# A change to a kernel

A Trainium2 kernel in Tile for eight cores. Each change is traced through the code before it is run; then its result is given, and at the end why.

## The inputs

From the reference program:

~~~python
kernel_name = 'mk_audio_tower_d1_tok_audfeat512_r4_936d05'
~~~

The reference program's inputs, by name, type and shape, before any split over the cores:

~~~text
x: bfloat16 [64, 32, 250]
L0_tok_W_ve: bfloat16 [128, 32]
L0_tok_b_ve: bfloat16 [128]
L0_tok_W_lin: bfloat16 [128, 128]
L0_tok_b_lin: bfloat16 [128]
L0_attn_w_qkv: bfloat16 [384, 128]
L0_attn_w_out: bfloat16 [128, 128]
L0_attn_b_out: bfloat16 [128]
L0_ffn_attn_w: bfloat16 [128, 1]
L0_ffn_attn_b: bfloat16 [1]
L0_ffn_gate_w: bfloat16 [128, 8]
L0_ffn_gate_b: bfloat16 [8]
L0_ffn_w1: bfloat16 [8, 128, 512]
L0_ffn_b1: bfloat16 [8, 512]
L0_ffn_w2: bfloat16 [8, 512, 128]
L0_ffn_b2: bfloat16 [8, 128]
~~~

## The kernel

This version passes the check below.

~~~python
import math
from contextlib import ExitStack
import numpy as np
import ml_dtypes
import concourse.bass as bass
import concourse.tile as tile
from concourse import mybir
from concourse.libnrt import (
    PhysicalAddress,
    get_dma_mask_from_physical,
    logical_to_physical_core_id,
)
F32 = mybir.dt.float32
BF = mybir.dt.bfloat16
U32 = mybir.dt.uint32
ACTF = mybir.ActivationFunctionType
ALU = mybir.AluOpType
AX = mybir.AxisListType
T = 250
HT = 125
D = 128
NB = 8
NH = 8
NE = 8
ALPHA = 0.1
DECAY = -math.log(0.9)
EPS = 1e-5
LIMIT = 64.0
def input_shard_spec():
    return {"x": (("core_a", "core_b", "hbm"), None, None)}
def _smoothing():
    a = np.zeros((T, T))
    a[0, 0] = 1.0
    for t in range(1, T):
        a[t] = (1 - ALPHA) * a[t - 1]
        a[t, t] += ALPHA
    m = 0.5 * (a + a[::-1, ::-1])
    d = np.zeros((T, T))
    for t in range(1, T):
        d[t, t] = 1.0
        d[t, t - 1] = -1.0
    return m @ d
def _consts():
    p = np.arange(128)
    eye = np.eye(128)
    cen = eye - 1.0 / 128
    mdt = _smoothing().T
    md = np.zeros((128, 2, T))
    md[:HT] = mdt.reshape(2, HT, T).transpose(1, 0, 2)
    diag = np.zeros((128, HT))
    k = np.arange(HT)
    diag[:HT] = np.exp(DECAY * np.maximum(k[:, None] - k[None, :], 0))
    q = np.arange(T)
    fq = np.zeros((128, T))
    fk = np.zeros((128, T))
    for j in range(4):
        r = 32 * j + 16
        fq[r] = 1.0
        fk[r] = np.where(q < HT, -q, 0)
        fq[r + 1] = (q >= HT)
        fk[r + 1] = np.where(q >= HT, -q, 0)
        fq[r + 2] = np.where(q < HT, -q, 0)
        fk[r + 2] = (q >= HT)
        fk[r + 3] = 1.0
    row0 = np.zeros((128, T))
    row0[0] = 1.0
    oc = np.full((128, 2), 1.0 / 128)
    dadd = np.zeros((128, HT))
    dadd[:HT] = np.maximum(k[:, None] - k[None, :], 0)
    bm = (p[:, None] // 32 == p[None, :] // 32).astype(float)
    a = np.concatenate([eye, cen, md.reshape(128, 2 * T)], axis=1)
    b = np.concatenate([diag, p[:, None], fq, fk, row0, oc, dadd, np.zeros((128, 1)), bm], axis=1)
    return a.astype(ml_dtypes.bfloat16), b.astype(ml_dtypes.bfloat16)
def op(engine, dur, alloc=None, wait=(), sets=(), free=(), lag=0.0):
    return {engine: dur} if dur else engine, alloc, wait, sets, free, lag
class Scheduler:
    LAT = 0.2
    SELF = 0.13
    WINDOW = 0.05
    def __init__(self, slots):
        self.busy = {e: 0.0 for e in ("PE", "ACT", "DVE", "POOL", "SP")}
        self.events, self.tasks = {}, []
        self.slots = {s: (0.0, None) for s in slots}
        self.slot, self.slot_of, self.turn = None, {}, 0
    def take(self, kind, fallback):
        if self.slot is not None and self.slot[0] in kind:
            return self.slot
        self.turn += 1
        return fallback[self.turn % len(fallback)]
    def add(self, prio, gen):
        self._next([prio, len(self.tasks), gen, None, (0.0, None)])
    def _next(self, task):
        try:
            task[3] = next(task[2])
            if task not in self.tasks:
                self.tasks.append(task)
        except StopIteration:
            if task in self.tasks:
                self.tasks.remove(task)
    def _after(self, point, engine):
        t, e = point
        return t if e is None else t + (self.SELF if e == engine and e != "PE" else 0.0 if e == engine else self.LAT)
    def _start(self, task, engine, _):
        _, alloc, wait, _, _, _ = task[3]
        t = max(self.busy[engine], self._after(task[4], engine))
        for w in wait:
            if w not in self.events:
                return None
            t = max(t, self._after(self.events[w], engine))
        slot = None
        if alloc is not None:
            free = [(self._after(v, engine), k) for k, v in self.slots.items() if k[0] in alloc and v is not None]
            if not free:
                return None
            f, slot = min(free)
            t = max(t, f)
        return t, slot
    def run(self):
        while self.tasks:
            ready = []
            for task in self.tasks:
                for option in task[3][0].items():
                    st = self._start(task, *option)
                    if st is not None:
                        ready.append((st[0] + option[1], st[0], task, st[1], option))
            best = {}
            for r in ready:
                if id(r[2]) not in best or r[0] < best[id(r[2])][0]:
                    best[id(r[2])] = r
            ready = list(best.values())
            first = min(ready, key=lambda r: r[1])
            engine = first[4][0]
            _, t, task, slot, (engine, dur) = min(
                (r for r in ready if r[4][0] == engine and r[1] <= first[1] + self.WINDOW),
                key=lambda r: (r[2][0], r[1]),
            )
            _, _, _, sets, free, lag = task[3]
            self.engine = engine
            end = t + dur
            self.busy[engine] = end
            for name in sets:
                self.events[name] = (end + lag, engine)
            task[4] = (end, engine)
            if slot is not None:
                self.slots[slot] = None
            self.slot = slot
            self._next(task)
            self.slot = None
            for tl in free:
                self.slots[self.slot_of.pop(tl())] = (end, engine)
            yield
def kernel(tc, ins, outs):
    nc = tc.nc
    PE, DVE, ACT, POOL, SP = nc.tensor, nc.vector, nc.scalar, nc.gpsimd, nc.sync
    out = outs[0]
    ca_np, cb_np = _consts()
    ca_d = nc.inline_tensor(ca_np, name="const_a")
    cb_d = nc.inline_tensor(cb_np, name="const_b")
    with ExitStack() as st:
        cp = st.enter_context(tc.sbuf_pool(name="consts", bufs=1))
        wk = st.enter_context(tc.sbuf_pool(name="work", bufs=2))
        ps_sc = st.enter_context(tc.psum_pool(name="ps_sc", bufs=1))
        ps_o = st.enter_context(tc.psum_pool(name="ps_o", bufs=1))
        ps_m = st.enter_context(tc.psum_pool(name="ps_m", bufs=1))
        sch = Scheduler([("sc", 0), ("sc", 1), ("po", 0), ("m", 0), ("m", 1), ("m", 2)])
        psum_of = [("m", i) for i in range(3)]
        pools = {"sc": ps_sc, "po": ps_o, "m": ps_m}
        def mt(shape, dt, name, kinds=("m",)):
            slot = sch.take(kinds, psum_of)
            tl = pools[slot[0]].tile(shape, dt, name=name, tag="%s%d" % slot)
            sch.slot_of[name_of(tl)] = slot
            return tl
        def name_of(tl):
            return id(tl)
        def rel(tl):
            return lambda: name_of(tl)
        nc.scalar.preload_act_table_set("exp_and_others")
        x_sb = cp.tile([128, 2, T], BF, name="x_sb")
        SP.dma_start(out=x_sb[:], in_=ins["x"][:, :, :].rearrange("(g b) c t -> (b c) g t", g=2))
        ca = cp.tile([128, 256 + 2 * T], BF, name="ca")
        ACT.dma_start(out=ca[:], in_=ca_d[:, :])
        ident = ca[:, 0:128]
        cen = ca[:, 128:256]
        mdt = ca[:, 256:].rearrange("p (c t) -> p c t", c=2)
        wlin = cp.tile([128, 128], BF, name="wlin")
        ACT.dma_start(out=wlin[:], in_=ins["L0_tok_W_lin"][:, :])
        wve = cp.tile([128, 32], BF, name="wve")
        ACT.dma_start(out=wve[:], in_=ins["L0_tok_W_ve"][:, :])
        wqkv = cp.tile([128, 3, 128], BF, name="wqkv")
        SP.dma_start(out=wqkv[:], in_=ins["L0_attn_w_qkv"][:, :].rearrange("(i o) h -> o i h", i=3))
        cb = cp.tile([128, 126 + 3 * T + 2 + HT + 1 + 128], BF, name="cb")
        SP.dma_start(out=cb[:], in_=cb_d[:, :])
        ediag = cb[0:HT, 0:HT]
        fq = cb[:, 126:126 + T]
        fk = cb[:, 126 + T:126 + 2 * T]
        row0 = cb[:, 126 + 2 * T:126 + 3 * T]
        dadd = cb[0:HT, 126 + 3 * T + 2:126 + 3 * T + 2 + HT]
        bmask = cb[:, 126 + 3 * T + 3 + HT:]
        onec = cb[:, 126 + 3 * T:126 + 3 * T + 1]
        bcol = cp.tile([128, 3], BF, name="bcol")
        for i, nm in enumerate(["L0_tok_b_ve", "L0_tok_b_lin", "L0_attn_b_out"]):
            SP.dma_start(out=bcol[:, i:i + 1], in_=ins[nm][:].rearrange("(p o) -> p o", o=1))
        wout = cp.tile([128, 128], BF, name="wout")
        SP.dma_start(out=wout[:], in_=ins["L0_attn_w_out"][:, :])
        aw = cp.tile([128, 1], BF, name="aw")
        SP.dma_start(out=aw[:], in_=ins["L0_ffn_attn_w"][:, :])
        gw_b = cp.tile([128, NE], BF, name="gw_b")
        SP.dma_start(out=gw_b[:], in_=ins["L0_ffn_gate_w"][:, :])
        gb_b = cp.tile([128, NE], BF, name="gb_b")
        SP.dma_start(
            out=gb_b[:],
            in_=ins["L0_ffn_gate_b"][:].rearrange("(o e) -> o e", o=1).to_broadcast([128, NE]),
        )
        w2p = cp.tile([128, 4, 256], BF, name="w2p")
        POOL.memset(w2p[:], 0.0)
        wq_p = cp.tile([128, 8, 32], BF, name="wq_p")
        POOL.memset(wq_p[:], 0.0)
        wk_p = cp.tile([128, 8, 32], BF, name="wk_p")
        POOL.memset(wk_p[:], 0.0)
        brow = cp.tile([HT, 256], BF, name="brow")
        NQ = 4
        qpads, vaugs = [], []
        for i in range(NQ):
            qp = cp.tile([128, 2, 2, T], BF, name=f"qpad{i}")
            (POOL if i == 0 else DVE).memset(qp[:], 0.0)
            qpads.append(qp)
            va = cp.tile([HT, 2, NH, 17], BF, name=f"vaug{i}")
            POOL.memset(va[:, :, :, 16:17], 1.0)
            vaugs.append(va)
        gls = [cp.tile([HT, 2, 2, 9], BF, name=f"gl{i}") for i in range(4)]
        for gl in gls:
            POOL.memset(gl[:], 1.0)
        mhalf = cp.tile([HT, 4], F32, name="mhalf")
        POOL.memset(mhalf[:], -0.5)
        b1p = cp.tile([128, 512], BF, name="b1p")
        DVE.memset(b1p[:], 0.0)
        b2p = cp.tile([128, 128], BF, name="b2p")
        DVE.memset(b2p[:], 0.0)
        SP.dma_start(out=b1p[0:NE, :], in_=ins["L0_ffn_b1"][:, :])
        SP.dma_start(out=b2p[0:NE, :], in_=ins["L0_ffn_b2"][:, :])
        NH_BUF = 3
        hbufs = []
        for i in range(NH_BUF):
            hb = cp.tile([128, 4, 256], BF, name=f"hbuf{i}")
            POOL.memset(hb[:, :, T:256], 0.0)
            hbufs.append(hb)
        fqb = cp.tile([128, NB, 2, T], BF, name="fqb")
        POOL.tensor_copy(fqb[:].rearrange("p b g t -> p (b g) t"), fq.unsqueeze(1).to_broadcast([128, 2 * NB, T]))
        w1s = [cp.tile([128, 512], BF, name=f"w1s{i}") for i in range(2 * NB)]
        w2s = [cp.tile([128, 4, 128], BF, name=f"w2s{i}") for i in range(2 * NB)]
        xT_ps = mt([HT, 2, 2, 128], BF, "xT_ps")
        for g in range(2):
            for c in range(2):
                PE.transpose(xT_ps[:, c, g, :], x_sb[:, g, c * HT:(c + 1) * HT], ident)
        xT = cp.tile([HT, 2, 2, 128], BF, name="xT")
        ACT.copy(xT[:], xT_ps[:])
        for i, dst in enumerate([wq_p, wk_p]):
            t_ps = mt([128, 128], F32, "wt_ps")
            PE.matmul(t_ps[:], lhsT=wqkv[:, i, :], rhs=ident, start=True, stop=True)
            DVE.tensor_copy(dst[:, :, 0:16], t_ps[:].rearrange("p (h d) -> p h d", h=8))
        wl_ps = mt([128, 256], F32, "wl_ps")
        PE.matmul(wl_ps[:], lhsT=wlin[:], rhs=ca[:, 0:256], start=True, stop=True)
        wl = cp.tile([128, 256], BF, name="wl")
        DVE.tensor_copy(wl[:], wl_ps[:])
        wve4 = cp.tile([128, 4, 32], BF, name="wve4")
        DVE.tensor_copy(wve4[:], wve[:].unsqueeze(1).to_broadcast([128, 4, 32]))
        xs_ps = mt([128, 2, T], F32, "xs_ps")
        for g in range(2):
            for c in range(2):
                PE.matmul(
                    xs_ps[:, g, :], lhsT=xT[:, c, g, :], rhs=mdt[0:HT, c, :],
                    start=(g == 0 and c == 0), stop=(c == 1), skip_group_check=True,
                )
        xs = cp.tile([128, 2, T], BF, name="xs")
        ACT.copy(xs[:], xs_ps[:])
        w2_ps = mt([128, 256], F32, "w2_ps")
        PE.matmul(w2_ps[:], lhsT=wve4[:].rearrange("p a b -> p (a b)"), rhs=wl[:], start=True, stop=True)
        for s in range(4):
            if s < 2:
                DVE.tensor_copy(w2p[32 * s:32 * s + 32, s, :], w2_ps[32 * s:32 * s + 32, :])
            else:
                ACT.copy(w2p[32 * s:32 * s + 32, s, :], w2_ps[32 * s:32 * s + 32, :])
        def prep_bias():
            bt_ps = mt([128, 4], F32, "bt_ps")
            PE.matmul(bt_ps[:, 0:1], lhsT=wl[:, 0:128], rhs=bcol[:, 0:1], start=True, stop=False, skip_group_check=True)
            PE.matmul(bt_ps[:, 0:1], lhsT=ident, rhs=bcol[:, 1:2], start=False, stop=True, skip_group_check=True)
            PE.matmul(bt_ps[:, 1:2], lhsT=wl[:, 0:128], rhs=bcol[:, 0:1], start=False, stop=False, skip_group_check=True)
            PE.matmul(bt_ps[:, 1:2], lhsT=ident, rhs=bcol[:, 1:2], start=False, stop=False, skip_group_check=True)
            PE.matmul(bt_ps[:, 1:2], lhsT=ident, rhs=bcol[:, 2:3], start=False, stop=True, skip_group_check=True)
            DVE.tensor_copy(btok[:], bt_ps[:, 0:2])
            bc_ps = mt([128, 2], F32, "bc_ps")
            PE.matmul(bc_ps[:], lhsT=cen, rhs=btok[:], start=True, stop=True)
            DVE.tensor_copy(bc[:], bc_ps[:])
        btok = cp.tile([128, 2], BF, name="btok")
        bc = cp.tile([128, 2], F32, name="bc")
        def prep_v():
            t_ps = mt([128, 128], F32, "wt_ps")
            PE.matmul(t_ps[:], lhsT=wqkv[:, 2, :], rhs=ident, start=True, stop=True)
            DVE.tensor_copy(wv[:], t_ps[:])
        def prep_rest():
            yield op("PE", 0.15, alloc="m")
            wo_ps = mt([128, 256], F32, "wo_ps")
            PE.matmul(wo_ps[:], lhsT=wout[:], rhs=ca[:, 0:256], start=True, stop=True)
            yield op("DVE", 0.33, free=[rel(wo_ps)])
            DVE.tensor_copy(wo[:], wo_ps[:])
            yield op("PE", 0.1, alloc="m")
            br_ps = mt([HT, 128], F32, "br_ps")
            PE.matmul(br_ps[:], lhsT=btok[:, 1:2].to_broadcast([128, HT]), rhs=ident, start=True, stop=True)
            yield op("DVE", 0.4, free=[rel(br_ps)])
            DVE.tensor_copy(brow[:].rearrange("p (j o) -> p j o", j=2), br_ps[:].unsqueeze(1).to_broadcast([HT, 2, 128]))
            yield op("POOL", 0.5, sets=["rest"])
            POOL.tensor_copy(awb[:], aw[:].to_broadcast([128, 128]))
            POOL.tensor_copy(gaw[:, 0:NE], gw_b[:])
            POOL.tensor_copy(gaw[:, NE:NE + 1], aw[:])
            POOL.tensor_copy(gb[:], gb_b[:])
            POOL.tensor_copy(iota[:], cb[:, 125:126])
        wv = cp.tile([128, 128], BF, name="wv")
        wo = cp.tile([128, 256], BF, name="wo")
        awb = cp.tile([128, 128], BF, name="awb")
        gaw = cp.tile([128, NE + 1], BF, name="gaw")
        gb = cp.tile([128, NE], F32, name="gb")
        iota = cp.tile([128, 1], F32, name="iota")
        def layernorm(src_ps, bias_col, dst, own='', sets=()):
            yield op("ACT", 0.56, free=[rel(src_ps)])
            hc = wk.tile([128, 2, T], BF, name="hc", tag="hc" + own, bufs=2 if own else 5)
            ACT.activation(hc[:], src_ps[:, :, :], ACTF.Identity, bias=bias_col)
            yield op("DVE", 0.33)
            sq = wk.tile([128, 2, T], BF, name="sq", tag="sq" + own, bufs=2 if own else 4)
            DVE.tensor_tensor(out=sq[:], in0=hc[:], in1=hc[:], op=ALU.mult)
            yield op("PE", 0.2, alloc="m")
            var_ps = mt([HT, 4], F32, "var_ps")
            for i in range(2):
                for c in range(2):
                    PE.matmul(
                        var_ps[:, 2 * i + c:2 * i + c + 1], lhsT=sq[:, i, c * HT:(c + 1) * HT],
                        rhs=onec, start=(i == 0 and c == 0), stop=True, skip_group_check=True,
                    )
            yield op("DVE", 0.07, free=[rel(var_ps)])
            var = wk.tile([HT, 4], F32, name="var", tag="var" + own, bufs=4)
            DVE.tensor_scalar(out=var[:], in0=var_ps[:], scalar1=EPS, scalar2=None, op0=ALU.add)
            yield op("POOL", 0.98)
            rs = wk.tile([HT, 4], BF, name="rs", tag="rs" + own, bufs=4)
            POOL.tensor_tensor(out=rs[:], in0=var[:], in1=mhalf[:], op=ALU.pow)
            yield op("PE", 0.26, alloc="m")
            rb_ps = mt([128, 2, T], F32, "rb_ps")
            for i in range(2):
                for c in range(2):
                    PE.matmul(
                        rb_ps[:, i, c * HT:(c + 1) * HT],
                        lhsT=rs[:, 2 * i + c:2 * i + c + 1].to_broadcast([HT, 128]),
                        rhs=ident[0:HT, 0:HT], start=(i == 0 and c == 0), stop=True, skip_group_check=True,
                    )
            yield op("DVE", 0.59, free=[rel(rb_ps)], sets=sets)
            DVE.tensor_tensor(out=dst[:], in0=hc[:], in1=rb_ps[:, :, :], op=ALU.mult)
        flag = cp.tile([1, 1], U32, name="flag")
        def guard_check():
            gm = []
            for w_p in (wq_p, wk_p):
                g_ps = mt([128, 2, 128], F32, "gm_ps")
                for g in range(2):
                    w = w_p[:, 4 * g:4 * g + 4, :].rearrange("p a b -> p (a b)")
                    PE.matmul(g_ps[:, g, :], lhsT=w, rhs=w, start=(g == 0), stop=True, skip_group_check=True)
                g_sb = wk.tile([128, 2, 128], BF, name="gm", tag="gm")
                DVE.tensor_tensor(out=g_sb[:], in0=g_ps[:], in1=bmask.unsqueeze(1).to_broadcast([128, 2, 128]), op=ALU.mult)
                gm.append(g_sb)
            yield 1
            bs = []
            for x, y in ((0, 1), (1, 0)):
                b_ps = mt([128, 2, 128], F32, "gb_ps")
                for g in range(2):
                    PE.matmul(b_ps[:, g, :], lhsT=gm[x][:, g, :], rhs=gm[y][:, g, :],
                              start=(g == 0), stop=True, skip_group_check=True)
                b_sb = wk.tile([128, 2, 128], BF, name="gB", tag="gB")
                ACT.copy(b_sb[:], b_ps[:])
                bs.append(b_sb)
            yield 1
            b2_ps = []
            for x, y in ((1, 0), (0, 1)):
                b_ps = mt([128, 2, 128], F32, "gb2_ps")
                for g in range(2):
                    PE.matmul(b_ps[:, g, :], lhsT=bs[x][:, g, :], rhs=bs[y][:, g, :],
                              start=(g == 0), stop=True, skip_group_check=True)
                b2_ps.append(b_ps)
            b2 = wk.tile([128, 2, 128], F32, name="gB2", tag="gB2", bufs=1)
            ACT.copy(b2[:], b2_ps[0][:])
            yield 1
            rows = wk.tile([128, 2], F32, name="rows", tag="rows", bufs=1)
            prod = wk.tile([128, 2, 128], F32, name="prod", tag="prod", bufs=1)
            for g in range(2):
                DVE.scalar_tensor_tensor(out=prod[:, g, :], in0=b2[:, g, :], scalar=1.0, in1=b2_ps[1][:, g, :],
                                         op0=ALU.mult, op1=ALU.mult, accum_out=rows[:, g:g + 1])
            hm = wk.tile([128, 4], F32, name="hm", tag="hm", bufs=1)
            DVE.tensor_copy(hm[:], bmask[:, 0::32])
            yield 1
            tr_ps = mt([1, 2, 4], F32, "tr_ps")
            for g in range(2):
                PE.matmul(tr_ps[:, g, :], lhsT=rows[:, g:g + 1], rhs=hm[:], start=(g == 0), stop=True, skip_group_check=True)
            yield 1
            ok = wk.tile([1, 8], F32, name="ok", tag="ok", bufs=1)
            DVE.tensor_scalar(out=ok[:], in0=tr_ps[:].rearrange("p g h -> p (g h)"), scalar1=(4.0 * LIMIT / D) ** 8,
                              scalar2=None, op0=ALU.is_le)
            okm = wk.tile([1, 1], F32, name="okm", tag="okm", bufs=1)
            DVE.tensor_reduce(out=okm[:], in_=ok[:], axis=AX.X, op=ALU.min)
            DVE.tensor_scalar(out=flag[:], in0=okm[:], scalar1=-1.0, scalar2=1.0, op0=ALU.mult, op1=ALU.add)
        def true_row_max():
            nonlocal psum_of
            psum_of = [("sc", i) for i in range(2)]
            mm = cp.tile([HT, 2, 2, 4, 32], BF, name="mm")
            DVE.memset(mm[:], 0.0)
            with tc.For_i(0, 4, 1) as i:
                h_ps = mt([128, 2, T], F32, "h_ps")
                for a in range(2):
                    PE.matmul(h_ps[:, a, :], lhsT=w2p[:, bass.ds(i, 1), 128:256].rearrange("p s o -> p (s o)"),
                              rhs=xs[:, a, :], start=(a == 0), stop=True, skip_group_check=True)
                nx = wk.tile([128, 2, T], BF, name="nx", tag="nx", bufs=1)
                for _ in layernorm(h_ps, bc[:, 0:1], nx, 'x'):
                    pass
                for a in range(2):
                    q_ps = mt([128, 2, T], F32, "q_ps")
                    k_ps = mt([128, 2, T], F32, "k_ps")
                    for g in range(2):
                        PE.matmul(q_ps[:, g, :], lhsT=wq_p[:, 4 * g:4 * g + 4, :].rearrange("p a b -> p (a b)"),
                                  rhs=nx[:, a, :], start=(g == 0), stop=True, skip_group_check=True)
                        PE.matmul(k_ps[:, g, :], lhsT=wk_p[:, 4 * g:4 * g + 4, :].rearrange("p a b -> p (a b)"),
                                  rhs=nx[:, a, :], start=(g == 0), stop=True, skip_group_check=True)
                    qx = wk.tile([128, 2, T], BF, name="qx", tag="qx", bufs=1)
                    DVE.scalar_tensor_tensor(
                        out=qx[:], in0=q_ps[:], scalar=1.0 / (4.0 * DECAY),
                        in1=fq.unsqueeze(1).to_broadcast([128, 2, T]), op0=ALU.mult, op1=ALU.add,
                    )
                    kx = wk.tile([128, 2, T], BF, name="kx", tag="kx", bufs=1)
                    DVE.tensor_tensor(out=kx[:], in0=k_ps[:], in1=fk.unsqueeze(1).to_broadcast([128, 2, T]), op=ALU.add)
                    qp = qpads[0]
                    for j in range(4):
                        DVE.tensor_copy(qp[32 * j:32 * j + 32, :, j % 2, :], qx[32 * j:32 * j + 32, :, :])
                    for g in range(2):
                        for j in range(4):
                            for c in range(2):
                                e_ps = mt([HT, T], F32, "e_ps")
                                rows = slice(64 * (j // 2), 64 * (j // 2) + 64)
                                PE.matmul(e_ps[:], lhsT=qp[rows, g, j % 2, c * HT:(c + 1) * HT], rhs=kx[rows, g, :],
                                          start=True, stop=False, skip_group_check=True)
                                PE.matmul(e_ps[:, c * HT:(c + 1) * HT], lhsT=dadd, rhs=ident[0:HT, 0:HT],
                                          start=False, stop=True, skip_group_check=True)
                                DVE.tensor_reduce(out=mm[:, c, g, j, 19:20], in_=e_ps[:], axis=AX.X, op=ALU.max, negate=True)
                    f_ps = mt([128, 2, T], F32, "f_ps")
                    for g in range(2):
                        for c in range(2):
                            PE.matmul(f_ps[:, g, c * HT:(c + 1) * HT], lhsT=mm[:, c, g].rearrange("p a b -> p (a b)"),
                                      rhs=ident[0:HT, 0:HT], start=(g == 0 and c == 0), stop=True, skip_group_check=True)
                    DVE.tensor_tensor(
                        out=fqb[:, bass.ds(i + 4 * a, 1), :, :].rearrange("p b g t -> p (b g) t"), in0=f_ps[:],
                        in1=fq.unsqueeze(1).to_broadcast([128, 2, T]), op=ALU.add,
                    )
            psum_of = [("m", i) for i in range(3)]
        n1 = [cp.tile([128, 2, T], BF, name=f"n1_{p}") for p in range(NB // 2)]
        n2 = [cp.tile([128, 2, T], BF, name=f"n2_{p}") for p in range(NB // 2)]
        attnT = [cp.tile([128, T], BF, name=f"attnT{b}") for b in range(NB)]
        oh = cp.tile([128, 2, NB], BF, name="oh")
        b1c = cp.tile([128, 4, 2 * NB], F32, name="b1c")
        gts = cp.tile([128, NB, 2], F32, name="gts")
        idx = cp.tile([128, NB, 8], U32, name="idx")
        def stage_ln1(p):
            yield op("PE", 0.26, alloc="m")
            h_ps = mt([128, 2, T], F32, "h_ps")
            for i in range(2):
                b = 2 * p + i
                PE.matmul(
                    h_ps[:, i, :], lhsT=w2p[:, b % 4, 128:256], rhs=xs[:, b // 4, :],
                    start=(i == 0), stop=True, skip_group_check=True,
                )
            yield from layernorm(h_ps, bc[:, 0:1], n1[p], sets=[("n1", p)])
        q_of, k_of = {}, {}
        def stage_q(b):
            nT = n1[b // 2][:, b % 2, :]
            yield op("PE", 0.26, alloc="m", wait=[("n1", b // 2)] + [("pv", 4 * (b - NQ) + 3)] * (b >= NQ))
            q_ps = mt([128, 2, T], F32, "q_ps")
            for g in range(2):
                PE.matmul(
                    q_ps[:, g, :], lhsT=wq_p[:, 4 * g:4 * g + 4, :].rearrange("p a b -> p (a b)"), rhs=nT,
                    start=(g == 0), stop=True, skip_group_check=True,
                )
            yield op("DVE", 0.59, free=[rel(q_ps)])
            q_sb = wk.tile([128, 2, T], BF, name="q_sb", tag="q_sb", bufs=4)
            DVE.scalar_tensor_tensor(
                out=q_sb[:], in0=q_ps[:], scalar=1.0 / (4.0 * DECAY),
                in1=fqb[:, b, :, :], op0=ALU.mult, op1=ALU.add,
            )
            qp = qpads[b % NQ]
            q_of[b] = qp
            for j in range(4):
                yield op("POOL", 0.54, sets=[("q", b)] if j == 3 else ())
                if b == 0 and j % 2:
                    ACT.copy(qp[32 * j:32 * j + 32, :, j % 2, :], q_sb[32 * j:32 * j + 32, :, :])
                else:
                    POOL.tensor_copy(qp[32 * j:32 * j + 32, :, j % 2, :], q_sb[32 * j:32 * j + 32, :, :])
        def stage_k(b):
            nT = n1[b // 2][:, b % 2, :]
            yield op("PE", 0.26, alloc="m", wait=[("n1", b // 2)] + [("pv", 4 * (b - NQ) + 3)] * (b >= NQ))
            k_ps = mt([128, 2, T], F32, "k_ps")
            for g in range(2):
                PE.matmul(
                    k_ps[:, g, :], lhsT=wk_p[:, 4 * g:4 * g + 4, :].rearrange("p a b -> p (a b)"), rhs=nT,
                    start=(g == 0), stop=True, skip_group_check=True,
                )
            yield op("DVE", 0.59, free=[rel(k_ps)], sets=[("k", b)])
            k_sb = wk.tile([128, 2, T], BF, name="k_sb", tag="k_sb", bufs=5)
            DVE.tensor_tensor(
                out=k_sb[:], in0=k_ps[:], in1=fk.unsqueeze(1).to_broadcast([128, 2, T]), op=ALU.add
            )
            k_of[b] = k_sb
        def stage_v(b):
            nT = n1[b // 2][:, b % 2, :]
            va = vaugs[b % NQ]
            yield op("PE", 0.13, alloc="m", wait=[("n1", b // 2)] + [("pv", 4 * (b - NQ) + 3)] * (b >= NQ))
            v_ps = mt([HT, 2, 128], F32, "v_ps")
            for c in range(2):
                PE.matmul(
                    v_ps[:, c, :], lhsT=nT[:, c * HT:(c + 1) * HT], rhs=wv[:],
                    start=(c == 0), stop=True, skip_group_check=True,
                )
            yield op("DVE", 0.33, free=[rel(v_ps)], sets=[("v", b)])
            DVE.tensor_copy(va[:, :, :, 0:16], v_ps[:].rearrange("p c (h d) -> p c h d", h=8))
        outs_ps = {}
        def attention(t):
            b, c, g = t // 4, t // 2 % 2, t % 2
            yield op("PE", 0.4, alloc=("sc",),
                     wait=[("q", b), ("k", b)] + [("score", t - 1)] * (t > 0), sets=[("score", t)])
            qp, k_sb, va = q_of[b], k_of[b], vaugs[b % NQ]
            sc = mt([128, 2, 512], F32, "sc", ("sc",))
            for jj in range(2):
                rows = slice(64 * jj, 64 * jj + 64)
                PE.matmul(
                    sc[0:HT, jj, 0:500], lhsT=k_sb[rows, g, c * HT:(c + 1) * HT],
                    rhs=qp[rows, g, :, :].rearrange("p a t -> p (a t)"),
                    start=True, stop=True, skip_group_check=True,
                )
            yield op("ACT", 0.884, free=[rel(sc)], wait=[("exp", t - 1)] * (t > 0), sets=[("exp", t)])
            pt = wk.tile([HT, 4, T], BF, name="pt", tag="pt", bufs=8)
            ACT.activation(
                pt[:].rearrange("p (a j) t -> p a (j t)", a=2), sc[0:HT, :, 0:500], ACTF.Exp, scale=DECAY
            )
            yield op({"DVE": 0.33, "POOL": 0.65}, None)
            (DVE if sch.engine == "DVE" else POOL).tensor_tensor(
                out=pt[:, :, c * HT:(c + 1) * HT], in0=pt[:, :, c * HT:(c + 1) * HT],
                in1=ediag.unsqueeze(1).to_broadcast([HT, 4, HT]), op=ALU.mult,
            )
            yield op("PE", 0.21, alloc=("po",) if t % 4 == 0 else None, wait=[("v", b)] + [("pv", t - 1)] * (t > 0),
                     sets=[("pv", t)])
            if t % 4 == 0:
                outs_ps[b] = mt([128, 2, NH, 17], F32, "po", ("po",))
            po = outs_ps[b]
            for j in range(4):
                h = 4 * g + j
                for qc in range(2):
                    PE.matmul(
                        po[:, qc, h, :], lhsT=pt[:, j, 122 * qc:122 * qc + 128], rhs=va[:, c, h, :],
                        start=(c == 0 and g == 0 and j == 0 and qc == 0), stop=(c == 1),
                        skip_group_check=True,
                    )
        def attn_out(b):
            yield op("DVE", 0.165, wait=[("pv", 4 * b + 3)])
            po = outs_ps.pop(b)
            rec = wk.tile([128, 2, NH], F32, name="rec", tag="rec", bufs=3)
            DVE.reciprocal(rec[:], po[:, :, :, 16])
            yield op("DVE", 0.335, free=[rel(po)])
            a_sb = wk.tile([128, 2, NH, 16], BF, name="a_sb", tag="a_sb", bufs=3)
            DVE.tensor_tensor(
                out=a_sb[:], in0=po[:, :, :, 0:16], in1=rec[:].unsqueeze(3).to_broadcast([128, 2, NH, 16]),
                op=ALU.mult,
            )
            yield op("PE", 0.13, alloc="m")
            at_ps = mt([128, 2, 128], BF, "at_ps")
            for qc in range(2):
                PE.transpose(at_ps[:, qc, :], a_sb[:, qc].rearrange("p h d -> p (h d)"), ident)
            yield op("DVE", 0.26, free=[rel(at_ps)], sets=[("at", b)])
            DVE.tensor_copy(attnT[b][:, 0:HT], at_ps[:, 0, 0:HT])
            DVE.tensor_copy(attnT[b][:, HT:T], at_ps[:, 1, 3:128])
        loaded = [False] * (NB // 2)
        mxs = {}
        def stage_max(p):
            yield op("PE", 0.26, alloc="m", wait=[("n2", p)])
            s_ps = mt([128, 2, T], F32, "s_ps")
            PE.matmul(s_ps[:].rearrange("p a t -> p (a t)"), lhsT=awb[:],
                      rhs=n2[p][:].rearrange("p a t -> p (a t)"), start=True, stop=True)
            yield op("DVE", 0.585, free=[rel(s_ps)], sets=[("mx", p)])
            mx_s = wk.tile([128, 2], F32, name="mx_s", tag="mx_s", bufs=4)
            DVE.tensor_reduce(out=mx_s[:], in_=s_ps[:], axis=AX.X, op=ALU.max)
            mxs[p] = mx_s
        def stage_post(p):
            yield op("PE", 0.52, alloc="m", wait=[("at", 2 * p), ("at", 2 * p + 1), "rest"])
            r_ps = mt([128, 2, T], F32, "r_ps")
            for i in range(2):
                b = 2 * p + i
                PE.matmul(r_ps[:, i, :], lhsT=w2p[:, b % 4, 128:256], rhs=xs[:, b // 4, :],
                          start=(i == 0), stop=False, skip_group_check=True)
                PE.matmul(r_ps[:, i, :], lhsT=wo[:, 128:256], rhs=attnT[b][:],
                          start=False, stop=True, skip_group_check=True)
            yield from layernorm(r_ps, bc[:, 1:2], n2[p], sets=[("n2", p)])
            yield op("PE", 0.2, alloc="m")
            gs_ps = mt([HT, 2, 2, 9], F32, "gs_ps")
            for i in range(2):
                for c in range(2):
                    PE.matmul(gs_ps[:, i, c, :], lhsT=n2[p][:, i, c * HT:(c + 1) * HT], rhs=gaw[:],
                              start=(i == 0 and c == 0), stop=True, skip_group_check=True)
            yield op("DVE", 0.1)
            g_sb = gls[p]
            DVE.tensor_copy(g_sb[:, :, :, 0:8], gs_ps[:, :, :, 0:8])
            yield op("DVE", 0.07, wait=[("mx", p)], free=[rel(gs_ps)])
            sd = wk.tile([HT, 2, 2], F32, name="sd", tag="sd", bufs=4)
            DVE.tensor_tensor(out=sd[:], in0=gs_ps[:, :, :, 8],
                              in1=mxs[p][0:HT, :].unsqueeze(2).to_broadcast([HT, 2, 2]), op=ALU.subtract)
            e = wk.tile([HT, 4], BF, name="e", tag="e", bufs=4)
            yield from small_exp(e[:], sd[:].rearrange("p i c -> p (i c)"), HT, 4, p < NEXP, ())
            yield op("PE", 0.25, alloc="m")
            lg_ps = mt([128, 2, 9], F32, "lg_ps")
            for i in range(2):
                for c in range(2):
                    PE.matmul(lg_ps[:, i, :], lhsT=e[:, 2 * i + c:2 * i + c + 1].to_broadcast([HT, 128]),
                              rhs=g_sb[:, i, c, :], start=(i == 0 and c == 0), stop=(c == 1), skip_group_check=True)
            n, b0 = 2, 2 * p
            yield op("DVE", 0.08)
            rse = wk.tile([128, 2, 1], F32, name="rse", tag="rse", bufs=4)
            DVE.reciprocal(rse[:], lg_ps[:, :, 8:9])
            yield op("DVE", 0.28, free=[rel(lg_ps)])
            lg = wk.tile([128, n, NE], F32, name="lg", tag="lg", bufs=4)
            for i in range(2):
                DVE.scalar_tensor_tensor(out=lg[:, i, :], in0=lg_ps[:, i, 0:8], scalar=rse[:, i, :], in1=gb[:],
                                         op0=ALU.mult, op1=ALU.add)
            yield op("DVE", 0.16)
            mx = wk.tile([128, n, 8], F32, name="mx", tag=f"mx{n}", bufs=4)
            bs = [b0, b0 + 1]
            for i, b in enumerate(bs):
                DVE.max(mx[:, i, :], lg[:, i, :])
            yield op("DVE", 0.16, sets=[("idx", p)])
            for i, b in enumerate(bs):
                DVE.max_index(idx[:, b, :], mx[:, i, :], lg[:, i, :])
            sch.add(20 + 2 * p, loads(p))
            df = wk.tile([128, n * 8], F32, name="df", tag=f"df{n}", bufs=4)
            yield op("DVE", 0.08)
            DVE.tensor_tensor(out=df[:].rearrange("p (a e) -> p a e", a=n), in0=mx[:],
                              in1=mx[:, :, 0:1].to_broadcast([128, n, 8]), op=ALU.subtract)
            sch.add(29, stage_hot(p))
            ex = wk.tile([128, n, 8], F32, name="ex", tag=f"ex{n}", bufs=4)
            yield from small_exp(ex[:].rearrange("p a e -> p (a e)"), df[:], 128, n * 8, p < NEXP, [("ex", p)])
            yield op("DVE", 0.16)
            z = wk.tile([128, n], F32, name="z", tag=f"z{n}", bufs=4)
            DVE.tensor_reduce(out=z[:], in_=ex[:], axis=AX.X, op=ALU.add)
            z2 = wk.tile([128, n], F32, name="z2", tag=f"z2{n}", bufs=4)
            DVE.tensor_tensor(out=z2[:], in0=ex[:, :, 0], in1=ex[:, :, 1], op=ALU.add)
            yield op("DVE", 0.07)
            z3 = wk.tile([128, n], F32, name="z3", tag=f"z3{n}", bufs=4)
            DVE.scalar_tensor_tensor(out=z3[:], in0=z[:], scalar=1e-9, in1=z2[:], op0=ALU.mult, op1=ALU.add)
            yield op("DVE", 0.08)
            rz = wk.tile([128, n], F32, name="rz", tag=f"rz{n}", bufs=4)
            DVE.reciprocal(rz[:], z3[:])
            yield op("DVE", 0.08, sets=[("gts", p)])
            DVE.tensor_tensor(out=gts[:, b0:b0 + n, :], in0=ex[:, :, 0:2],
                              in1=rz[:].unsqueeze(2).to_broadcast([128, n, 2]), op=ALU.mult)
        def loads(p):
            for b in (2 * p, 2 * p + 1):
                for k in range(2):
                    yield op("SP", 1.3, wait=[("idx", p)], sets=[("w", b, k)], lag=2.2)
                    ex_id = SP.value_load(idx[0:1, b, k:k + 1], min_val=0, max_val=NE - 1)
                    SP.dma_start(
                        out=w1s[2 * b + k][:],
                        in_=ins["L0_ffn_w1"][bass.ds(ex_id, 1), :, :].rearrange("e d h -> d (e h)"),
                    )
                    SP.dma_start(
                        out=w2s[2 * b + k][:],
                        in_=ins["L0_ffn_w2"][bass.ds(ex_id, 1), :, :].rearrange("e (p c) o -> p (e c) o", c=4),
                    )
            loaded[p] = True
        def stage_hot(p):
            n, b0 = 2, 2 * p
            yield op("DVE", 0.07, wait=[("idx", p)])
            idf = wk.tile([128, n, 2], F32, name="idf", tag=f"idf{n}", bufs=4)
            DVE.tensor_copy(idf[:], idx[:, b0:b0 + n, 0:2])
            yield op("DVE", 0.13, sets=[("oh", p)])
            DVE.tensor_scalar(out=oh[:, :, b0:b0 + n].rearrange("p k b -> p b k"), in0=idf[:], scalar1=iota[:],
                              scalar2=None, op0=ALU.is_equal)
            yield op("PE", 0.1, alloc="m")
            bs_ps = mt([128, 4, 2, n], F32, "bs_ps")
            for c in range(4):
                PE.matmul(bs_ps[:, c].rearrange("p k b -> p (k b)"), lhsT=b1p[:, c::4],
                          rhs=oh[:, :, b0:b0 + n], start=(c == 0), stop=True, skip_group_check=True)
            yield op("DVE", 0.08, free=[rel(bs_ps)], sets=[("b1", p)])
            DVE.tensor_copy(b1c[:].rearrange("p c (k b) -> p c k b", k=2)[:, :, :, b0:b0 + n], bs_ps[:])
        NEXP = 2
        def small_exp(dst, src, m, n, direct, sets):
            yield op("ACT", 0.1, sets=sets)
            if direct:
                ACT.activation(dst, src, ACTF.Exp)
                return
            th = wk.tile([m, n], F32, name="th", tag=f"th{n}", bufs=4)
            ACT.activation(th[:], src, ACTF.Tanh, scale=0.5)
            yield op("DVE", 0.07)
            den = wk.tile([m, n], F32, name="den", tag=f"den{n}", bufs=4)
            DVE.tensor_scalar(out=den[:], in0=th[:], scalar1=-1.0, scalar2=1.0, op0=ALU.mult, op1=ALU.add)
            yield op("DVE", 0.17 if n > 4 else 0.1)
            rden = wk.tile([m, n], F32, name="rden", tag=f"rden{n}", bufs=4)
            DVE.reciprocal(rden[:], den[:])
            yield op("DVE", 0.08)
            DVE.scalar_tensor_tensor(out=dst, in0=th[:], scalar=1.0, in1=rden[:], op0=ALU.add, op1=ALU.mult)
        ys = {}
        def ffn(u):
            b, k = u // 2, u % 2
            p = b // 2
            nT = n2[p][:, b % 2, :]
            w1k = w1s[2 * b + k]
            yield op("PE", 1.03 if k == 0 and b < 4 else 0.52, alloc=("sc",), wait=[("n2", p), ("w", b, k), ("oh", p), ("score", 4 * NB - 1)]
                     + [("hid", u - 1)] * (u > 0), sets=[("hid", u)])
            h_ps = mt([128, 2, 512], F32, "h_ps", ("sc",))
            on_pe = k == 0 and b < 4
            for c in range(4):
                o = h_ps[:, c // 2, (c % 2) * T:(c % 2) * T + T]
                PE.matmul(o, lhsT=w1k[:, c::4], rhs=nT, start=(c % 2 == 0), stop=not on_pe, skip_group_check=True)
                if on_pe:
                    PE.matmul(o, lhsT=b1p[:, c::4], rhs=oh[:, 0, b:b + 1].to_broadcast([128, T]),
                              start=False, stop=True, skip_group_check=True)
            h_sb = hbufs[u % NH_BUF]
            before = [("exp", 4 * NB - 1)] + [("ex", q) for q in range(NEXP)] + [("gelu", u - 1)] * (u > 0) + [("out", u - NH_BUF)] * (u >= NH_BUF)
            if on_pe:
                yield op("ACT", 0.93, wait=before, sets=[("gelu", u)], free=[rel(h_ps)])
                ACT.activation(
                    h_sb[:, :, 0:T].rearrange("p (a j) t -> p a j t", a=2),
                    h_ps[:, :, 0:500].rearrange("p a (j t) -> p a j t", j=2), ACTF.Gelu,
                )
            elif k == 0:
                yield op("DVE", 1.1, wait=[("b1", p)], free=[rel(h_ps)])
                hb = wk.tile([128, 4, T], BF, name="hb", tag="hb")
                DVE.tensor_tensor(
                    out=hb[:].rearrange("p (a j) t -> p a j t", a=2),
                    in0=h_ps[:, :, 0:500].rearrange("p a (j t) -> p a j t", j=2),
                    in1=b1c[:, :, b].rearrange("p (a j) -> p a j", a=2).unsqueeze(3).to_broadcast([128, 2, 2, T]),
                    op=ALU.add,
                )
                yield op("ACT", 0.93, wait=before, sets=[("gelu", u)])
                ACT.activation(h_sb[:, :, 0:T], hb[:], ACTF.Gelu)
            else:
                yield op("ACT", 1.41, wait=before + [("b1", p)], free=[rel(h_ps)], sets=[("gelu", u)])
                for c in range(4):
                    ACT.activation(h_sb[:, c, 0:T], h_ps[:, c // 2, (c % 2) * T:(c % 2) * T + T], ACTF.Gelu,
                                   bias=b1c[:, c, NB + b:NB + b + 1])
        def ffn_out(u):
            b, k = u // 2, u % 2
            h_sb = hbufs[u % NH_BUF]
            yield op("PE", 0.7, alloc=("po", "m") if k == 0 else None, wait=[("gelu", u)] + [("out", u - 1)] * (u > 0),
                     sets=[("out", u)])
            if k == 0:
                ys[b] = mt([128, 2, 2, 128], F32, "y_ps", ("po", "m"))
            y_ps = ys[b]
            for j in range(2):
                for c in range(4):
                    PE.matmul(
                        y_ps[:, k, j, :], lhsT=h_sb[:, c, j::2], rhs=w2s[2 * b + k][:, c, :],
                        start=(k == 0 and c == 0 and j == 0), stop=False, skip_group_check=True,
                    )
                PE.matmul(y_ps[:, k, j, :], lhsT=oh[:, k, b:b + 1].to_broadcast([128, 128]), rhs=b2p[:],
                          start=False, stop=True, skip_group_check=True)
        def combine(b):
            p = b // 2
            yield op("ACT", 0.48, wait=[("out", 2 * b + 1)], free=[lambda: name_of(ys[b])], sets=[("eo", b)])
            y_ps = ys[b]
            eo = wk.tile([HT, 2, 256], BF, name="eo", tag="eo")
            ACT.activation(eo[:], y_ps[0:HT].rearrange("p k j o -> p k (j o)"), ACTF.Gelu)
            yield op("POOL", 0.5, wait=[("gts", p)])
            eb = wk.tile([HT, 256], F32, name="eb", tag="eb")
            POOL.tensor_scalar(out=eb[:], in0=eo[:, 0, :], scalar1=gts[0:HT, b, 0:1], scalar2=None, op0=ALU.mult)
            yield op("POOL", 0.5)
            POOL.tensor_tensor(out=eb[:], in0=eb[:], in1=brow[:], op=ALU.add)
            yield op("DVE", 0.4, wait=[("res", b)], free=[lambda: name_of(res[b])])
            acc = wk.tile([HT, 256], F32, name="acc", tag="acc")
            DVE.scalar_tensor_tensor(
                out=acc[:], in0=eo[:, 1, :], scalar=gts[0:HT, b, 1:2], in1=res[b][:].rearrange("p j o -> p (j o)"),
                op0=ALU.mult, op1=ALU.add,
            )
            yield op("DVE", 0.34)
            r = round_of(b)
            DVE.tensor_tensor(out=o_sb[r][:, b - R0[r], :], in0=eb[:], in1=acc[:], op=ALU.add)
            if b == R0[r] + RN[r] - 1:
                send(tc, cc, r, o_sb, gath)
                pending.append(r)
        res = {}
        def residual(b):
            yield op("PE", 0.27, alloc="m", wait=[("out", 2 * b + 1)], sets=[("res", b)])
            r_ps = mt([HT, 2, 128], F32, "r1_ps")
            for j in range(2):
                PE.matmul(r_ps[:, j, :], lhsT=xs[:, b // 4, j::2], rhs=w2p[:, b % 4, 0:128],
                          start=(j == 0), stop=False, skip_group_check=True)
                PE.matmul(r_ps[:, j, :], lhsT=attnT[b][:, j::2], rhs=wo[:, 0:128],
                          start=False, stop=True, skip_group_check=True)
            res[b] = r_ps
        RN = [2, 2, 1, 1, 1, 1]
        R0 = [sum(RN[:r]) for r in range(len(RN))]
        o_sb = [cp.tile([HT, n, 256], BF, name=f"o_sb{r}") for r, n in enumerate(RN)]
        gath = [cp.tile([HT, 8, n, 256], BF, name=f"gath{r}") for r, n in enumerate(RN)]
        out_v = out[:, :, :].rearrange("(r b) (p j) o -> p r b (j o)", r=8, j=2)
        def round_of(b):
            return max(r for r in range(len(RN)) if R0[r] <= b)
        with tc.collective(
            replica_groups=[list(range(8))], shared_outs=[g[:] for g in gath], sems=len(RN)
        ) as cc:
            E = mybir.EngineType
            with tc.manual_schedule(engines={E.Activation, E.PE, E.DVE, E.Pool, E.SP}):
                pending = []
                QL, KL, VL, LL, AL, PP = 6, 5, 3, 16, 2, [14, 20, 26, 28]
                def step(gen, n=1):
                    for _ in range(n):
                        next(gen, None)
                ln0, ln1, gc = stage_ln1(0), stage_ln1(1), guard_check()
                step(gc)
                prep_bias()
                step(ln0, 3)
                step(gc)
                step(ln0, 2)
                step(gc)
                step(ln0, 2)
                step(ln1, 3)
                step(gc, 2)
                step(ln0, 1)
                prep_v()
                step(ln1, 1)
                step(gc, 9)
                step(ln0, 2)
                step(ln1, 2)
                unsafe = nc.values_load(flag[0:1, 0:1], min_val=0, max_val=1)
                with tc.If(unsafe > 0):
                    true_row_max()
                for gen in (stage_q(0), stage_k(0), stage_v(0)):
                    step(gen, 9)
                step(ln1, 9)
                for name in (("n1", 0), ("n1", 1), ("q", 0), ("k", 0), ("v", 0)):
                    sch.events[name] = (0.0, None)
                sch.add(8, prep_rest())
                for p in (2, 3):
                    sch.add(8 * p - LL, stage_ln1(p))
                for b in range(1, NB):
                    sch.add(4 * b - QL, stage_q(b))
                    sch.add(4 * b - KL, stage_k(b))
                    sch.add(4 * b - VL, stage_v(b))
                for t in range(4 * NB):
                    sch.add(t, attention(t))
                for b in range(NB):
                    sch.add(4 * b + AL, attn_out(b))
                for p in range(NB // 2):
                    sch.add(PP[p], stage_post(p))
                    sch.add(PP[p], stage_max(p))
                for u in range(2 * NB):
                    sch.add(30 + u, ffn(u))
                    sch.add(32 + u, ffn_out(u))
                for b in range(NB):
                    sch.add(32 + 2 * b, combine(b))
                    sch.add(32 + 2 * b, residual(b))
                for _ in sch.run():
                    if pending and loaded[-1]:
                        store(tc, cc, pending, RN, R0, o_sb, gath, out_v)
                        pending.clear()
def send(tc, cc, r, o_sb, gath):
    for arm in tc.SwitchCoreId([mybir.EngineType.Pool], n=256):
        rank = arm.logical % 8
        if rank == 0:
            continue
        base = arm.logical - rank
        par = arm.node_id_4 & 1
        phys0 = logical_to_physical_core_id(base, par, trn_type="TRN2")
        pa = PhysicalAddress.from_phys(phys0)
        cc.remote_dma(
            gath[r][:, rank], o_sb[r][:], remote_sem=cc.sems[r], pid=pa.pnc, routing_id=pa.rid,
            dma_engine_mask=get_dma_mask_from_physical(int(arm) % 128, phys0),
        )
def store(tc, cc, rounds, RN, R0, o_sb, gath, out_v):
    nc = tc.nc
    for arm in tc.SwitchCoreId([mybir.EngineType.Pool, mybir.EngineType.SP], n=256):
        rank = arm.logical % 8
        if rank:
            continue
        par = arm.node_id_4 & 1
        phys = [logical_to_physical_core_id(arm.logical + k, par, trn_type="TRN2") for k in range(8)]
        total = sum(bin(get_dma_mask_from_physical(p, phys[0])).count("1") for p in phys[1:])
        for r in rounds:
            n, b0 = RN[r], R0[r]
            nc.sync.dma_start(out=out_v[:, 0, b0:b0 + n, :], in_=o_sb[r][:])
            if r == 0:
                cc.wait_entry_barrier(synchronizes=[g[:] for g in gath])
            cc.wait_inc(cc.sems[r], total, acquire=[gath[r][:]])
            for i in range(n):
                nc.sync.dma_start(out=out_v[:, 1:8, b0 + i, :], in_=gath[r][:, 1:8, i, :])
~~~

## The check

Each version is built for the chip and then run in the instruction-level simulator with its race detector on. The run must end, and the outputs must be finite and agree with the reference within bounds. A version can fail by a data race, a semaphore race, a deadlock, NaN or inf, wrong values, a read of memory that it has not written, or a refusal by the build. The simulator fills memory that was never written with NaN and refuses most reads of bytes that still belong to an earlier tile. Tile gives a tile its slot at its first write; tiles of one tag take their slots in the order in which the code first writes them, while other ready work may be reordered; a deadlock over slots is found when the kernel is built.

## Change 1, to the kernel above

~~~diff
--- before.py
+++ after.py
@@ -87,8 +87,12 @@
             return self.slot
         self.turn += 1
         return fallback[self.turn % len(fallback)]
-    def add(self, prio, gen):
-        self._next([prio, len(self.tasks), gen, None, (0.0, None)])
+    def add(self, prio, gen, want=None):
+        task = [prio, len(self.tasks), gen, want, (0.0, None)]
+        if want is None:
+            self._next(task)
+        else:
+            self.tasks.append(task)
     def _next(self, task):
         try:
             task[3] = next(task[2])
@@ -807,7 +811,8 @@
                 QL, KL, VL, LL, AL, PP = 6, 5, 3, 16, 2, [14, 20, 26, 28]
                 def step(gen, n=1):
                     for _ in range(n):
-                        next(gen, None)
+                        want = next(gen, None)
+                    return want
                 ln0, ln1, gc = stage_ln1(0), stage_ln1(1), guard_check()
                 step(gc)
                 prep_bias()
@@ -823,15 +828,16 @@
                 step(ln1, 1)
                 step(gc, 9)
                 step(ln0, 2)
-                step(ln1, 2)
+                want = step(ln1, 2)
                 unsafe = nc.values_load(flag[0:1, 0:1], min_val=0, max_val=1)
                 with tc.If(unsafe > 0):
                     true_row_max()
                 for gen in (stage_q(0), stage_k(0), stage_v(0)):
                     step(gen, 9)
-                step(ln1, 9)
-                for name in (("n1", 0), ("n1", 1), ("q", 0), ("k", 0), ("v", 0)):
-                    sch.events[name] = (0.0, None)
+                sch.add(0, ln1, want)
+                for name, at in (("n1", 0), 0.0), (("q", 0), 1.8), (("k", 0), 1.2), (("v", 0), 1.6):
+                    sch.events[name] = (at, None)
+                sch.busy["DVE"] = sch.busy["ACT"] = sch.busy["POOL"] = 1.4
                 sch.add(8, prep_rest())
                 for p in (2, 3):
                     sch.add(8 * p - LL, stage_ln1(p))
~~~

### Trace

1. The diff, hunk by hunk.
 - `Scheduler.add` gains `want=None`; with a value, the task is appended with that value as `task[3]` and `_next` is not called.
 - `step` returns the last value that its generator yielded.
 - `want = step(ln1, 2)` keeps ln1's pending operation; `step(ln1, 9)` goes and `sch.add(0, ln1, want)` replaces it. This moves the writes of `rs`, `rb_ps` and `n1[1]` into the scheduled region; tags "rs" and "m0".."m2" are touched.
 - The seeded events lose `("n1", 1)` and gain times; three entries of `sch.busy` become 1.4. No hardware semaphore is edited.

2. Where does ln1 stand when `want` is taken? The yields of `stage_ln1(1)` are: 1 PE (h_ps), 2 ACT (hc), 3 DVE (sq), 4 PE (var_ps), 5 DVE (var), 6 POOL (rs), 7 PE (rb_ps), 8 DVE (the product). `step(ln1, 3)` emits the h_ps matmuls and the hc activation and stops at yield 3. `step(ln1, 1)` emits sq and stops at 4. `step(ln1, 2)` emits var_ps and then var, and stops at 6. So `want` is `op("POOL", 0.98)`, a tuple of six: `({"POOL": 0.98}, None, (), (), (), 0.0)`. The generator's next code is the `POOL.tensor_tensor` for rs, exactly the operation that `want` describes. Nothing is skipped or emitted twice.

3. Could calling `_next` in `add` have mattered? It would have emitted rs without booking it. The branch `self.tasks.append(task)` avoids that. `run` unpacks `task[3]` in `_start`, finds no alloc and no waits, takes `task[4] = (0.0, None)`, and then `_next` emits rs and stores the PE operation. `task not in self.tasks` is false, since the same list object is there, so no duplicate appears.

4. Trips of the ln1 task. First: POOL starts at 1.4 at the earliest, emits rs, and the task becomes `op("PE", 0.26, alloc="m")`. Middle: `alloc` is the string "m"; `k[0] in alloc` holds for ("m",0..2) and not for "sc" or "po". The slot is set to None, `self.slot = slot`, and `take(("m",), ...)` returns it, so rb_ps gets that slot's tag and `slot_of` records it. Last: `op("DVE", 0.59, free=[rel(rb_ps)], sets=[("n1", 1)])` sets the event, emits the product, meets StopIteration and is removed from the list; then the free loop pops rb_ps and gives the slot back. Every slot taken is returned.

5. Is `("n1", 1)` still produced for each reader? `stage_q`, `stage_k` and `stage_v` for b=2 and b=3 wait on `("n1", b // 2)`. `_start` returns None while the name is absent. The event is added in the same trip that emits the `n1[1]` write, and a reader can be chosen only in a later trip. Thus the reader's code follows the writer's code, and Tile tracks the dependency. For b=1 the wait is `("n1", 0)`, seeded after ln0's ninth `next` (3+2+2+1 make eight, the next two finish it). Closed by `sets=[("n1", p)]`.

6. Do the other seeded names correspond to emitted code? `stage_q(0)` has six yields and `stage_k(0)`, `stage_v(0)` two each; nine steps exhaust all three. `q_of[0]`, `k_of[0]` and `vaugs[0]` are filled before `attention(0)`. The loop header unpacks pairs such as `(("q", 0), 1.8)`, so `name` is the tuple key. With engine None, `_after` returns the bare time. The numbers influence the scheduler's choices; they are not themselves hardware waits.

7. PSUM at the boundary. ln1's h_ps and var_ps are last read by hc and var, emitted before the `If`. The q, k and v tiles of batch 0 are read inside their own steps. The scheduler's claim that all six slots are free is then true in program order; any unfinished hardware read is covered by Tile's release wait on the one-buffer tag. Stale `slot_of` entries remain from the manual part, but `mt` overwrites an entry when an id recurs, so a pop returns the live slot. rb_ps starts with `start=(i == 0 and c == 0)`; its later matmuls write disjoint columns whose bits that start cleared, and the Trainium skill's page "PSUM — Partial Sum Buffer" states that those overwrite.

8. The SBUF rings. ln1's hc stays live longer now. Tag "hc" has five buffers: ln0 is done, ln1, ln2 and ln3 may overlap, and post tiles come at priority 14 and up. The seventh hc would be the one to reuse ln1's slot, and ln1 has priority 0 with no event to wait for. "sq" has four, each read by its own next PE operation. "rs" and "var" have four; ln1 no longer writes rs before batch 0's q, k and v, which do not use that tag. `true_row_max` uses the tags with 'x'. No ring is reused before its readers are emitted.

9. Can the new order stop the schedule or make a slot cycle? ln1 holds one of three m slots and its next operation, on DVE, has no event wait, so it always returns. The pt ring has eight buffers that the scheduler does not model: exp(t) emitted ahead of pv(t-8) would be dangerous. `("v", 0)` at 1.6 lets pv(0) go soon after the first exp, and each exp costs 0.884, so eight of them take about 7. ln1 adds 0.26 on PE and 0.59 on DVE, far short of that lag. k_sb with five and q_sb with four are bounded by the `("pv", 4 * (b - NQ) + 3)` waits, which are unchanged.

10. Does the `If` break ln1? var is written before it and rs after it, as in the earlier order. `true_row_max` ends with `psum_of` restored, and `sch.slot` is None there. fqb is rewritten there before `stage_q(0)` reads it.

11. The tail. `send` and `store` are driven by combine and `loaded[-1]`. The "out", "hid" and "gelu" chains still order every u, so rounds likely finish in order, and the yield after the last combine lets `store` run. Shifts of about a microsecond at the start do not reach these lines.

12. Weighing. No fault has been found; no operand or shape differs. The riskiest new access is the read of `n1[1]` by the q, k and v matmuls of batches 2 and 3, now that the event is no longer seeded; `sets=[("n1", p)]` on the emitting operation closes it. What remains is a reordered schedule that meets an unmodelled ring, which looks remote. The forecast is a pass.

Verdict before the run: it passes the check (chance of passing: 90 in 100).

### Result

The version passed the check.

## Why change 1 passed

A near version deadlocked:

~~~text
concourse.bass_interp.DeadlockException: Deadlock detected!
Tile q_ps_600 (needed by I-601, InstMatmult from kernel.py::483) is waiting for a slot of tag 'm0' of pool 'ps_m' (bufs=1); all of that tag's slots are held by var_ps_375.
If the tiles on a line above must be live at the same time, raise bufs= for their tag or give some of them another tag.
Core 0, ins I-602, InstMatmult from kernel.py::483 deadlocked waiting for instruction I-601, InstMatmult from kernel.py::483 to start in instruction I-602
Core 0, ins I-604, InstTensorScalarPtr from kernel.py::489 deadlocked waiting for instruction I-602, InstMatmult from kernel.py::483 to complete in instruction I-604
[cut]
~~~

From that version to this one:

~~~diff
--- before.py
+++ after.py
@@ -829,5 +829,5 @@
                 step(gc, 9)
                 step(ln0, 2)
-                want = step(ln1, 1)
+                want = step(ln1, 2)
                 unsafe = nc.values_load(flag[0:1, 0:1], min_val=0, max_val=1)
                 with tc.If(unsafe > 0):
@@ -836,6 +836,7 @@
                     step(gen, 9)
                 sch.add(0, ln1, want)
-                for name in (("n1", 0), ("q", 0), ("k", 0), ("v", 0)):
-                    sch.events[name] = (0.0, None)
+                for name, at in (("n1", 0), 0.0), (("q", 0), 1.8), (("k", 0), 1.2), (("v", 0), 1.6):
+                    sch.events[name] = (at, None)
+                sch.busy["DVE"] = sch.busy["ACT"] = sch.busy["POOL"] = 1.4
                 sch.add(8, prep_rest())
                 for p in (2, 3):
~~~

The weak place is the boundary between manual stepping and the scheduler, where ln1 is suspended and may own a PSUM tile. `want = step(ln1, 2)` runs past the `var` write, so `var_ps` has its last reader emitted before `stage_q(0)` starts. ln1 is then parked before `rs`, holding only SBUF tiles.

The near version's `want = step(ln1, 1)` stopped one operation earlier: `var_ps` written, `var` not yet emitted. The message names exactly that pair: q_ps_600, needed by I-601, waits for 'm0', which var_ps_375 holds.

The tag is not chance. Between the two tiles `true_row_max` calls `mt` 41 times as traced: `h_ps`, `var_ps`, `rb_ps`, then twice `q_ps`, `k_ps`, 16 `e_ps` and `f_ps`. `stage_q(0)`'s tile is thus the 42nd after ln1's `var_ps`, and 42 is a multiple of 3, so the rotation returns to the same tag. The passing version reuses m0 the same way, but the read comes first.

The rule, from the message and the stated checker, where `tc.manual_schedule` fixes the engines' order: with bufs=1, a tile's last read must not be emitted on its engine behind work that needs the next tile of that tag. The new `sch.busy` and event times order host choices only.

The trace in hindsight. The forecast was right. Step 7 decided it: "ln1's h_ps and var_ps are last read by hc and var, emitted before the `If`"; step 2 supplied the yield count behind it. Step 7 did not work out that the next m tile lands on `var_ps`'s own tag, 42 `mt` calls later, but its reason covers that case. One remark in step 8 is false and harmless: it says that ln1 "no longer writes rs before batch 0's q, k and v", but the earlier version wrote rs after them too, since `step(ln1, 9)` stood below the loop over `stage_q(0)`, `stage_k(0)` and `stage_v(0)`. The pt-ring timing in step 9 and the round order in step 11 rested on estimates and wait lists, not on a traced schedule; the pass shows that neither did harm in this build and simulator run, and says nothing more about a chip.

To carry over. When a generator that emits kernel code is suspended and handed to a scheduler, list the one-buffer PSUM tiles it has written but not finished reading at that yield, and follow the tag rotation to the next tile emitted.
